# A change to a kernel

A Trainium2 kernel in raw Bass. Each change is traced through the code before it is run; then its result is given, and at the end why.

## The inputs

From the reference program:

~~~python
kernel_name = 'mk_flamingo_gated_d4_seqx_r4_5de89a'
~~~

The reference program's inputs, by name, type and shape:

~~~text
x: float32 [2, 1024, 256]
ctx_1024: float32 [2, 154, 256]
g_xattn: float32 [4]
g_ffn: float32 [4]
L0_xattn_Wq: float32 [256, 256]
L0_xattn_bq: float32 [256]
L0_xattn_Wks: float32 [256, 256]
L0_xattn_bks: float32 [256]
L0_xattn_Wvs: float32 [256, 256]
L0_xattn_bvs: float32 [256]
L0_xattn_Wkc: float32 [256, 256]
L0_xattn_bkc: float32 [256]
L0_xattn_Wvc: float32 [256, 256]
L0_xattn_bvc: float32 [256]
L0_xattn_Wo: float32 [256, 256]
L0_xattn_bo: float32 [256]
L0_ffn_Wg: float32 [256, 8]
L0_ffn_bg: float32 [8]
L0_ffn_W1: float32 [8, 256, 256]
L0_ffn_b1: float32 [8, 256]
L0_ffn_W2: float32 [8, 256, 256]
L0_ffn_b2: float32 [8, 256]
L1_xattn_ln_gamma: float32 [256]
L1_xattn_ln_beta: float32 [256]
L1_xattn_w_q: float32 [256, 1024]
L1_xattn_w_kv: float32 [256, 2048]
L1_xattn_w_out: float32 [1024, 256]
L1_xattn_b_out: float32 [256]
L1_xattn_gate: float32 [1]
L1_ffn_w_gate: float32 [16, 256]
L1_ffn_w1_e: float32 [16, 128, 256]
L1_ffn_w3_e: float32 [16, 128, 256]
L1_ffn_w2_e: float32 [16, 256, 128]
L1_ffn_w1_s: float32 [256, 256]
L1_ffn_w3_s: float32 [256, 256]
L1_ffn_w2_s: float32 [256, 256]
L2_xattn_Wq: float32 [256, 256]
L2_xattn_bq: float32 [256]
L2_xattn_Wk: float32 [256, 256]
L2_xattn_bk: float32 [256]
L2_xattn_Wv: float32 [256, 256]
L2_xattn_bv: float32 [256]
L2_xattn_Wp: float32 [256, 256]
L2_xattn_bp: float32 [256]
L2_ffn_wqkv: float32 [2, 256, 1536]
L2_ffn_q_scale: float32 [2, 64]
L2_ffn_k_scale: float32 [2, 64]
L2_ffn_wo: float32 [2, 512, 256]
L2_ffn_ln_g: float32 [2, 256]
L2_ffn_ln_b: float32 [2, 256]
L2_ffn_w1: float32 [2, 256, 1364]
L2_ffn_b1: float32 [2, 1364]
L2_ffn_w2: float32 [2, 682, 256]
L2_ffn_b2: float32 [2, 256]
L3_ffn_gate_w: float32 [1024, 256]
L3_ffn_up_w: float32 [1024, 256]
L3_ffn_down_w: float32 [256, 1024]
L3_ffn_s_in: float32 [1]
L3_ffn_s_in_down: float32 [1]
~~~

## The kernel

This version passes the check below. Parts that the changes do not touch are left out, as marked.

~~~python
from contextlib import ExitStack
from itertools import zip_longest
import numpy as np
import concourse.bass as bass
from concourse import mybir
F32 = mybir.dt.float32
BF16 = mybir.dt.bfloat16
I32 = mybir.dt.int32
F32R = mybir.dt.float32r
ALU = mybir.AluOpType
ACT = mybir.ActivationFunctionType
AX = mybir.AxisListType
P = 128
D = 256
C = D // P
B, S = 2, 1024
NTOK = B * S
T = NTOK // P
G = 4
GT = T // G
GN = NTOK // G
SC = 154
# ... lines 23 to 28 stand in the diff
PASSES = [(0, 0), (0, 1), (1, 0)]
class Steps:
    def __init__(self, eng, sem):
        self.eng, self.sem, self.n = eng, sem, 0
    def __call__(self, ins):
        self.n += 1
        return ins.then_inc(self.sem, 1)
    def settle(self):
        if self.n:
            self.eng.wait_ge(self.sem, self.n)
# ... lines 39 to 43 left out
    def sb(self, ctx, name, shape, dt=F32):
        self.names += 1
        return ctx.enter_context(self.nc.sbuf_tensor(f"{name}_{self.names}", shape, dt))
    def sem(self, ctx, name):
        self.names += 1
        s = self.nc.alloc_semaphore(f"{name}_{self.names}")
        ctx.callback(self.ended.append, s)
        return s
# ... lines 52 to 55 left out
class RowStats:
# ... lines 57 to 60 left out
    def take(self, v, step, src, tiles):
        for t in tiles:
            step(v.bn_stats(self.st[:, t, :], src[:, t, :]))
        step.settle()
        for t in tiles:
            step(v.bn_aggr(self.mv[:, t, :], self.st[:, t, :]))
    def root_table(self, act):
        act.activation(self.warm[:, 1:2], self.warm[:, 0:1], ACT.Sqrt)
def layer_norm(net, src, xT, again=False, keep=None, gain=None, shift=None, after=None, arrived=None, taken=True):
    nc = net.nc
    shared = (4, 9, 14) if xT is not None else range(1, T, 2)
    with ExitStack() as ctx:
# ... lines 73 to 77 left out
        xn = keep if keep is not None else net.sb(ctx, "xn", [P, T, D])
        vec = net.sem(ctx, "ln_vec")
# ... lines 80 to 148 left out
        ins = pe.matmul(out, lhsT(a).bitcast(F32R), rhs(b).bitcast(F32R), start=start and n == 0,
                        stop=stop and n == len(PASSES) - 1, skip_group_check=True)
    return ins
def upper(v, dst, src):
    return v.tensor_copy(dst.bitcast(F32R), src)
def rest(engine, dst, src, up_part):
    return engine.tensor_tensor(dst.bitcast(F32R), src, up_part, ALU.subtract)
def feed_forward(net, xT, y, units, func, gate, down, value=None, gbias=None, vbias=None, select=None,
                 route=None, init=None, scale=None, rows=False, then=None, beside=None, landed=None, masks=None, masks_landed=None, fetch=()):
    nc = net.nc
    U = len(units)
    N = G * U
    NH = 3
    AHEAD = 3
    NW = AHEAD + 2
    any_mul = value is not None or route is not None
    with ExitStack() as ctx:
# ... lines 166 to 168 left out
        two = lambda name, shape: [net.sb(ctx, f"{name}_{part}", shape) for part in ("upper", "rest")]
        h_parts = two("hidden", [P, NH, GN])
        x_parts = two("x", [P, 2, C, GN])
        w_parts = two("weights", [P, NW, 3, C * P])
# ... lines 173 to 181 left out
        up_done = net.sem(ctx, "up_done")
# ... lines 183 to 190 left out
        vec = net.sem(ctx, "ff_vec")
# ... lines 192 to 309 left out
        def _(v):
# ... lines 311 to 319 left out
            def take(g):
                v.wait_ge(down_done, (g + 1) * U)
                for k in range(GT // 2):
                    t = g * GT + 2 * k
                    ins = v.scalar_tensor_tensor(
                        y[:, t:t + 2, :].rearrange("p t d -> p (t d)"), net.ps[:, Y + k, :],
                        1.0 if scale is None else scale, y[:, t:t + 2, :].rearrange("p t d -> p (t d)"),
                        ALU.mult, ALU.add)
                ins.then_inc(y_done, 1)
                if then is None and not rows:
                    return
                v.wait_ge(y_done, g + 1)
                if then is not None:
                    x, factor = then
                    for t in range(g * GT, (g + 1) * GT, 2):
                        xs, ys = (ap[:, t:t + 2, :].rearrange("p t d -> p (t d)") for ap in (x, y))
                        step(v.scalar_tensor_tensor(xs, ys, factor, xs, ALU.mult, ALU.add))
                    step.settle()
                net.rows.take(v, step, y if then is None else x, range(g * GT, (g + 1) * GT))
            def hidden(i):
# ... lines 340 to 367 left out
                rest(v, h_parts[1][0:m, hb, :], dst, h_parts[0][0:m, hb, :]).then_inc(hidden_ready, 1)
# ... lines 369 to 383 left out
def tensor_logits(net, pe, xT, wg, done):
    for c in range(C):
        for g in range(G):
            ins = pe.matmul(net.ps[32 * g:32 * g + 32, 0, :], wg[:, c, :], xT[:, c, g * GN:(g + 1) * GN],
                            start=c == 0, stop=c == C - 1, skip_group_check=True)
# ... lines 389 to 398 stand in the diff
    with ExitStack() as ctx:
        sb = lambda name, shape, dt=F32: net.sb(ctx, name, shape, dt)
        two = lambda name, shape: [sb(f"{name}_{part}", shape) for part in ("upper", "rest")]
# ... lines 402 to 404 left out
        chosen, ones = sb("chosen_bf16", [P, T, E], BF16), sb("ones_bf16", [P, 1], BF16)
# ... lines 406 to 417 stand in the diff
        counted, counts_ready, placed, pick_turned, init_ready, init_done, init_taken = (
            sem(n) for n in ("counted", "counts", "placed", "pick_turned", "init_ready", "init_done", "init_taken"))
        slots_ready, expert_ready, turned, x_upper, x_split, w_upper, w_split = (
            sem(n) for n in ("slots", "expert", "turned", "x_upper", "x_split", "w_upper", "w_split"))
# ... lines 422 to 431 stand in the diff
        def _(sp):
            def load(i):
                if i >= NX:
                    sp.wait_ge(turned, i - NX + 1)
                sp.dma_start(xs[:, i % NX], rows(slots_x, i)).then_inc(x_in[i % NX], 16)
# ... lines 437 to 440 left out
            for i in range(NX):
                load(i)
            for i in range(NB):
                if i + NX < NB:
                    load(i + NX)
# ... lines 446 to 451 stand in the diff
                pe.wait_ge(x_in[i % NX], 16 * (i // NX + 1))
                if i >= len(XB):
                    pe.wait_ge(x_split, i - len(XB) + 1)
# ... lines 455 to 459 left out
            def up(i):
# ... lines 461 to 464 left out
                for u in range(2):
# ... lines 466 to 472 stand in the diff
                pe.wait_ge(hidden_ready, i + 1)
# ... lines 474 to 510 left out
            pe.wait_ge(init_taken, 2 * G)
# ... lines 512 to 521 left out
        def _(act):
            experts = {}
            def weights_upper(i):
                experts[i] = act.value_load(expert[0:1, i:i + 1], min_val=0, max_val=E - 1)
                if i >= NW:
                    act.wait_ge(down_done, i - NW + 1)
                act.copy(w_parts[0][:, i % NW, :].bitcast(F32R),
# ... lines 529 to 537 stand in the diff
            act.copy(same[:], w("same")).then_inc(consts_ready, 1)
            act.wait_ge(logits_done, 1)
            act.activation(lgT[:], net.ps[:, 0, :], ACT.Identity, bias=const("L0_bg")).then_inc(lgT_ready, 1)
            act.wait_ge(counted, 1)
            act.copy(counts[:], net.ps[:, 3, 0:1].broadcast_to([P, P])).then_inc(counts_ready, 1)
            act.wait_ge(pick_turned, 1)
            act.copy(pickT[:], net.ps[:, 0, :]).then_inc(init_ready, 1)
            act.wait_ge(expert_ready, 1)
            act.wait_ge(w.landed, 16)
# ... lines 547 to 550 left out
            for i in range(NB):
                act.wait_ge(up_done, i + 1)
                if i >= 2:
                    act.wait_ge(hidden_ready, i - 1)
                for u in range(2):
                    at = slice(u * BLOCK, (u + 1) * BLOCK)
                    ins = act.activation(h[:, i % 2, at], net.ps[:, GATE + i % 2, at], ACT.Gelu,
                                         bias=b1[:, bass.ds(experts[i], 1), u])
                ins.then_inc(act_done, 1)
# ... lines 560 to 572 stand in the diff
            for i in range(NB):
                e = pool.value_load(expert[0:1, i:i + 1], min_val=0, max_val=E - 1)
                pool.wait_ge(w_upper, i + 1)
                for u in range(2):
                    at = slice(512 * u, 512 * (u + 1))
# ... lines 578 to 589 stand in the diff
            def do(ins):
                step(ins)
# ... lines 592 to 598 stand in the diff
                if i >= NH:
                    v.wait_ge(down_done, i - NH + 1)
                do(upper(v, h_parts[0][:, i % NH, :], h[:, i % 2, :]))
                rest(v, h_parts[1][:, i % NH, :], h[:, i % 2, :], h_parts[0][:, i % NH, :]).then_inc(hidden_ready, 1)
            def take_y(i):
                v.wait_ge(down_done, i + 1)
                if i >= NY:
                    v.wait_ge(stored[i % NY], 16 * (i // NY))
                v.tensor_copy(yb[:, i % NY, :], net.ps[:, Y + i % 2, :]).then_inc(y_taken, 1)
# ... lines 608 to 635 left out
            v.tensor_copy(slots[:], slot[:]).then_inc(slots_ready, 1)
# ... lines 637 to 640 left out
            for g in range(G):
                v.wait_ge(init_done, g + 1)
                for k in range(2):
                    t = g * GT + 2 * k
                    xk = x[:, t:t + 2, :].rearrange("p t d -> p (t d)")
                    v.scalar_tensor_tensor(xk, net.ps[:, Y + 2 * (g % 2) + k, :], scale, xk, ALU.mult, ALU.add)\
                        .then_inc(init_taken, 1)
            for i in range(2):
                rest_x(i)
            for i in range(NB):
                hidden(i)
                if i + 2 < NB:
                    rest_x(i + 2)
# ... lines 654 to 667 stand in the diff
        E, GR = 16, 4
        self.row_half = row_half
        self.net, self.xT, self.wg, self.rank_row = net, xT, wg, rank
        sb = lambda name, shape, dt=F32: net.sb(ctx, name, shape, dt)
# ... lines 672 to 681 left out
        self.key = sb("keys_of_order", [P, T, E])
        self.tot = sb("total", [P, T])
        self.w = sb("weights", [P, T, E])
        self.rest = sb("rest", [P, T, E])
        self.part = sb("part_bf16", [P, T, E], BF16)
# ... lines 687 to 695 left out
        self.vec = net.sem(ctx, "route_vec")
# ... lines 697 to 701 left out
        net = self.net
# ... lines 703 to 710 left out
    def choose(self, v):
        E, GR = 16, 4
        step = Steps(v, self.vec)
        sc, best, pair, rank, low, top = self.sc, self.best, self.pair, self.rank, self.low, self.top
        w, part, parts, rest_, tot = self.w, self.part, self.parts, self.rest, self.tot
# ... lines 716 to 779 left out
        net = self.net
        pe.wait_ge(self.parts_ready, 1)
        for half in range(G // 2):
# ... lines 783 to 792 left out
def linear_attention(net, xT, x, w, tg, lw):
    nc = net.nc
    H, HD = 16, 16
# ... lines 796 to 812 left out
        sem = lambda name: net.sem(ctx, f"la_{name}")
# ... lines 814 to 822 left out
        vec = sem("vec")
# ... lines 824 to 1065 left out
BLK = 16
QITEM = 1024
# ... lines 1068 to 1094 left out
def quantised_ffn(net, x, w, cv, tg, gsc, out, stored):
    nc = net.nc
    I = QITEM
    IC = I // P
    NB = QITEM // BLK
    NX, NW = G, 6
# ... lines 1101 to 1106 left out
    with ExitStack() as ctx:
        sb = lambda name, shape, dt=F32: net.sb(ctx, name, shape, dt)
        sem = lambda name: net.sem(ctx, f"qf_{name}")
        xn = sb("xn", [P, T, D])
        layer_norm(net, x, None, keep=xn)
# ... lines 1112 to 1115 left out
        wq = sb("weights_q", [P, 3, 2, QITEM], BF16)
# ... lines 1117 to 1142 left out
        gate_done, up_done, silu_done, up_used, down_done, y_taken = (
            sem("gate"), sem("up"), sem("silu"), sem("up_used"), sem("down"), sem("y"))
        vec, small_steps, value_steps = sem("vec"), sem("small"), sem("values")
        identb = net.identb
        half = lambda bank: net.ps[:, bank, :].bitcast(BF16)
# ... lines 1148 to 1261 left out
            def take(t):
                v.wait_ge(down_done, t // 2 * 2 + 2)
                v.scalar_tensor_tensor(x[:, t, :], net.ps[:, DOWN, t % 2 * D:(t % 2 + 1) * D], fac[:, 2:3], x[:, t, :],
                                       ALU.mult, ALU.add).then_inc(y_taken, 1)
# ... lines 1266 to 1349 left out
        def _(act):
            def silu(t):
# ... lines 1352 to 1354 left out
                act.activation(sg[:, t % 2, :], net.ps[:, GATE:GATE + 2, :].rearrange("p a n -> p (a n)"), ACT.Silu,
                               scale=fac[:, 0:1]).then_inc(silu_done, 1)
# ... lines 1357 to 1375 left out
            def take(n):
                kind, k, _ = items[n]
                act.wait_ge(turned, n + 1)
                bank = half(TURN)
                if kind == "x":
                    ins = act.copy(xqT[:, :, k * GN:(k + 1) * GN], bank.rearrange("p (c n) -> p c n", c=C))
                elif kind == "w" and k[0] < 2:
                    m, c = k
                    ins = act.copy(guT[:, :, m, c * 512:(c + 1) * 512].rearrange("p c (o n) -> p o c n", n=P),
                                   bank.rearrange("p (o c n) -> p o c n", o=4, c=2))
                elif kind == "w":
                    ins = act.copy(dnT[:, :, k[1] * P:(k[1] + 1) * P], bank.rearrange("p (i o) -> p i o", o=P))
                else:
                    if k >= 2:
                        act.wait_ge(down_done, k - 1)
                    ins = act.copy(hqT[:, k % 2, :, :].rearrange("p i n -> p (i n)"), bank)
                ins.then_inc(taken, 1)
# ... lines 1393 to 1414 left out
def three(pe, out, lhsT, rhs, start, stop):
    for n, (a, b) in enumerate(PASSES):
# ... lines 1417 to 1423 stand in the diff
    two = lambda ctx, name, shape: [net.sb(ctx, f"{name}_{part}", shape) for part in ("upper", "rest")]
    with ExitStack() as outer:
        xT = net.sb(outer, "xT", [P, C, NTOK])
        kT = two(outer, "keys", [P, HP, B * SC])
        vv = net.sb(outer, "values", [P, B, H * 64])
        vz = net.sb(outer, "tail_values", [P, B, H, 64])
        wq = two(outer, "wq", [P, C, H * 64])
        wo = two(outer, "wo", [P, HP, D])
        gbo = net.sb(outer, "gated_bias", [P, D])
# ... lines 1433 to 1439 stand in the diff
            wv = two(ctx, "wv", [P, C, H * 64])
# ... lines 1441 to 1447 stand in the diff
            @block.tensor
            def _(pe):
                pe.wait_ge(ctx_ready, 1)
                for hp in range(HP):
                    if hp % 4 == 0:
                        pe.wait_ge(wk_ready, hp // 4 + 1)
                    if hp >= 4:
                        pe.wait_ge(k_taken, hp - 3)
# ... lines 1456 to 1459 left out
                pe.wait_ge(tails_ready, 1)
                pe.wait_ge(wv_ready, 2)
                for n, (b, tail, half) in enumerate(v_items):
                    if n >= 4:
                        pe.wait_ge(v_taken, n - 3)
                    for c in range(C):
                        if tail:
                            lhsT = [p[:, c, b].rearrange("p s n -> p (s n)") for p in ct]
                        else:
                            lhsT = [p[:, c, b * SC:b * SC + P] for p in cx]
                        ins = three(pe, net.ps[:, 4 + n % 4, :], lhsT,
                                    [p[:, c, half * 512:(half + 1) * 512] for p in wv], c == 0, c == C - 1)
# ... lines 1472 to 1477 stand in the diff
                    act.copy(wk[0][:, :, s].bitcast(F32R), w("wk")[:, :, s]).then_inc(wk_upper, 1)
# ... lines 1479 to 1530 stand in the diff
                        ins = v.tensor_copy(vv[:, b, half * 512:(half + 1) * 512], src)
                    else:
                        for i in range(4):
                            r = slice(SEG * i, SEG * i + SEG)
                            mine = lambda ap: ap.rearrange("p (q i) d -> p i q d", i=4)[:, i]
# ... lines 1536 to 1541 stand in the diff
            DU = 2 * U
            SLOT, TB, TAILB, RING = 0, 4, 5, 6
# ... lines 1544 to 1552 left out
            ex = carve([NE, 4, SC])
            pb = carve([NPB, 4 * (P + SEG)])
            qT = two(ctx, "q_pair", [P, 3, GN])
            oT = two(ctx, "oT", [P, HP, GN])
            mn = net.sb(ctx, "row_least", [P, 2, 2, 2])
# ... lines 1558 to 1563 stand in the diff
            vec = sem("vec")
            block = ctx.enter_context(nc.Block())
# ... lines 1566 to 1576 left out
            place = {item: n for n, item in enumerate(ring)}
# ... lines 1578 to 1581 left out
            def _(pe):
                def enter(item):
                    if place[item] >= 2:
                        pe.wait_ge(taken, place[item] - 1)
                def project_q(u, a):
                    g, hp = group(u), (u % QUADS) * 2 + a
# ... lines 1588 to 1594 left out
                def scores(n):
# ... lines 1596 to 1599 left out
                    for a in range(2):
                        hp = (u % QUADS) * 2 + a
# ... lines 1602 to 1623 left out
                def weighted(u, a):
# ... lines 1625 to 1633 left out
                    for e in range(2):
                        h = (u % QUADS) * 4 + 2 * a + e
                        ins = pe.matmul(out[64 * e:64 * e + 64, :], vz[:, b, h, :], tT[:],
                                        start=False, stop=True)
                    ins.then_inc(made, 1)
# ... lines 1639 to 1644 stand in the diff
                        for hp in range(HP):
                            ins = three(pe, out[:, m * D:(m + 1) * D],
# ... lines 1647 to 1652 stand in the diff
                for u in range(U + 2):
                    for d in range(2):
# ... lines 1655 to 1670 left out
            def _(act):
                def take_q(u, a):
                    act.wait_ge(made, place["q", u, a] + 1)
                    act.activation(qT[0][:, qslot(u, a), :].bitcast(F32R), bank(("q", u, a)), ACT.Copy, scale=-0.125)\
                        .then_inc(item_upper, 1)
                def exps(n):
# ... lines 1677 to 1680 left out
                    for h in range(4):
                        a, e = divmod(h, 2)
                        ins = act.activation(ex[:, n % NE, h, :], net.ps[:, SLOT + 2 * s + e, a * SC:(a + 1) * SC],
                                             ACT.Exp, bias=mn[:, s, e, a:a + 1], scale=-1.0,
                                             accum_out=sm[:, n % NE, h:h + 1])
                    ins.then_inc(exped, 1)
# ... lines 1687 to 1692 stand in the diff
                for u in range(U + 2):
                    for d in range(2):
# ... lines 1695 to 1703 left out
                            take_q(u + 1, d)
                net.rows.root_table(act)
# ... lines 1706 to 1711 stand in the diff
                    if n >= NPB:
                        pool.wait_ge(t_done, n - NPB + 1)
                    main = pb[:, n % NPB, 0:4 * P].rearrange("p (h n) -> p h n", h=4)
                    tail = pb[:, n % NPB, 4 * P:].rearrange("p (h n) -> p h n", h=4)[:, :, 0:TAIL]
# ... lines 1716 to 1722 left out
                    if k == 8 and g + 1 < G:
                        pool.wait_ge(x_upper, g + 1)
                        rest(pool, xg[1][:, (g + 1) % 2], whole_x(g + 1), xg[0][:, (g + 1) % 2]).then_inc(x_ready, 1)
            @block.vector
            def _(v):
# ... lines 1728 to 1737 left out
                def take_turned(n):
# ... lines 1739 to 1744 left out
                    if j == GT - 1:
                        if u >= 1:
                            v.wait_ge(made, place["o", u - 1, 1] + 1)
# ... lines 1748 to 1752 left out
                def rest_o(u, a):
                    v.wait_ge(item_upper, uppers["o", u, a] + 1)
                    k = (u % QUADS) * 2 + a
                    rest(v, oT[1][:, k, :], bank(("o", u, a)), oT[0][:, k, :]).then_inc(taken, 1)
                def add_y(g, k):
                    v.wait_ge(made, place["y", g, k] + 1)
# ... lines 1759 to 1761 left out
                    v.scalar_tensor_tensor(xs, bank(("y", g, k)), factor, xs, ALU.mult, ALU.add).then_inc(taken, 1)
                step = Steps(v, vec)
# ... lines 1764 to 1769 stand in the diff
                    for d in range(2):
                        n = u * GT + 2 * d
# ... lines 1772 to 1801 left out
LH, LD = 8, 64
WIN = S // P
def shifted_norm(net, y, hT, gain, shift, after):
# ... lines 1805 to 1807 left out
    with ExitStack() as ctx:
# ... lines 1809 to 1816 left out
        xn = net.sb(ctx, "xn", [P, T, D])
        vec = net.sem(ctx, "sn_vec")
# ... lines 1819 to 1831 left out
        order = [(c, g) for c in range(C) for g in range(G)]
# ... lines 1833 to 1913 left out
    def __init__(self, net, ctx, layer, load=True):
        two = lambda name, shape: [net.sb(ctx, f"{name}_{part}", shape) for part in ("upper", "rest")]
# ... lines 1916 to 1945 left out
def local_heads(net, b, y, lw, qT, kT, vv):
    nc = net.nc
    HD = LH * LD
    HP = LH // 2
    NB, NSP, LAG = 3, 2, 2
    HALF = LD // 2
    with ExitStack() as ctx:
        two = lambda name, shape: [net.sb(ctx, f"{name}_{part}", shape) for part in ("upper", "rest")]
# ... lines 1954 to 1958 left out
        sem = lambda s: net.sem(ctx, f"heads_{s}")
        y_turned, h_upper, h_ready, h_first = sem("y_turned"), sem("h_upper"), sem("h_ready"), sem("h_first")
        qkv_done, squared, ss_ready, sd_ready, inv_ready = sem("qkv"), sem("sq"), sem("ss"), sem("sd"), sem("inv")
        parts, added, rotated, turned, upper_out, rest_out, v_out, vec = (
            sem("parts"), sem("added"), sem("rot"), sem("turned"), sem("upper_out"), sem("rest_out"), sem("v_out"), sem("vec"))
# ... lines 1964 to 2098 left out
def local_attend(net, b, y, lw, qT, kT, vv):
    nc = net.nc
    N = 2 * WIN
    NPB = 4
# ... lines 2103 to 2105 left out
        two = lambda name, shape: [net.sb(ctx, f"{name}_{part}", shape) for part in ("upper", "rest")]
# ... lines 2107 to 2111 left out
        sem = lambda s: net.sem(ctx, f"local_{s}")
# ... lines 2113 to 2259 left out
def local_attention(net, y, lw):
    HD = LH * LD
    with ExitStack() as ctx:
        two = lambda name, shape: [net.sb(ctx, f"{name}_{part}", shape) for part in ("upper", "rest")]
        qT = two("qT", [P, LH // 2, S])
        kT = two("keysT", [P, LH // 2, S])
# ... lines 2266 to 2269 left out
def local_ffn(net, y, w, then=None, beside=None):
# ... lines 2271 to 2281 left out
def joint_attention(net, x, tg, arrived, constants, clear_slots):
    nc = net.nc
    H, HD = 16, 16
# ... lines 2285 to 2293 left out
    QT = S // P
    two = lambda ctx, name, shape: [net.sb(ctx, f"{name}_{part}", shape) for part in ("upper", "rest")]
    head = lambda u: (u // H, u % H)
    with ExitStack() as outer:
# ... lines 2298 to 2310 left out
        def stack(sp, u, stacked=stacked):
# ... lines 2312 to 2322 left out
        with ExitStack() as ctx:
# ... lines 2324 to 2347 left out
            XB, IB, VB = 0, 4, 0
# ... lines 2349 to 2461 left out
        with ExitStack() as ctx:
            NPB, STEPS, AHEAD = 4, NK // 2, 6
# ... lines 2464 to 2647 left out
                pool.tensor_scalar(gbo[:], w_out("bo"), tg, None, ALU.mult).then_inc(bias_ready, 1)
# ... lines 2649 to 2713 left out
            wo_upper, wo_ready = sem("wo_upper"), sem("wo_ready")
# ... lines 2715 to 2777 left out
                def add(g):
                    for k in range(2 * g, 2 * g + 2):
                        v.wait_ge(projected, k + 1)
                        xk = x[:, 2 * k:2 * k + 2, :].rearrange("p t d -> p (t d)")
                        v.scalar_tensor_tensor(xk, net.ps[:, YB + k % 4, :], tg, xk, ALU.mult, ALU.add)\
                            .then_inc(y_taken, 1)
                        if k > 0:
                            v.wait_ge(y_taken, k)
                            net.rows.take(v, step, x, range(2 * k - 2, 2 * k))
# ... lines 2787 to 2813 left out
class Weights:
    def __init__(self, net, ctx, name, load=True, cut=None):
        self.net = net
        self.dram, where = net.packs[name]
        self.memory = net.sb(ctx, name, [P, self.dram.shape[1]])
        self.landed = net.sem(ctx, f"{name}_landed")
# ... lines 2820 to 2829 left out
    def fetch(self, sp):
# ... lines 2831 to 2841 left out
def gated_layers(nc, x_in, packs, out):
    with ExitStack() as ctx:
        net = Net(nc, ctx)
        net.packs = packs
        net.ps = ctx.enter_context(nc.psum_tensor("psum", [P, 8, 512], F32))
        x = net.sb(ctx, "x_tok", [P, T, D])
        tg = net.sb(ctx, "tanh_gates", [P, 9])
        cross_factor = net.sb(ctx, "cross_factor", [P, 1])
        net.identb = net.sb(ctx, "identity_bf16", [P, P], BF16)
        x_in_done = [net.sem(ctx, f"x_landed{g}") for g in range(G)]
        gates_ready = net.sem(ctx, "gates_ready")
        stored = net.sem(ctx, "stored")
        net.rows = RowStats(net, ctx)
# ... lines 2855 to 2863 left out
        const = Weights(net, ctx, "const")
        net.ident, net.ones, net.ctxT = const("ident"), const("ones"), const("ctxT")
        net.down, net.over, net.up, net.under = const("down"), const("over"), const("up"), const("under")
        def constants():
            with nc.Block() as block:
                @block.scalar
                def _(act):
                    act.wait_ge(const.landed, 16)
                    act.activation(tg[:], const("gates"), ACT.Tanh).then_inc(gates_ready, 1)
                    act.copy(net.identb[:], net.ident)
                @block.tensor
                def _(pe):
                    pe.wait_ge(const.landed, 16)
# ... lines 2877 to 2880 left out
        slots_x = nc.dram_tensor("slots_x", (NB0 * BLOCK, D), F32).ap()
        slots_y = nc.dram_tensor("slots_y", (NB0 * BLOCK, D), F32).ap()
        slots_cleared = net.sem(ctx, "slots_cleared")
        def clear_slots(sp, zeros):
            sp.dma_start(slots_x.rearrange("(n p) d -> p n d", p=P),
                         zeros.unsqueeze(1).broadcast_to([P, NB0 * BLOCK // P, D])).then_inc(slots_cleared, 16)
        joint_attention(net, x, tg[:, 0:1], x_in_done, constants, clear_slots)
# ... lines 2888 to 2901 stand in the diff
            w = Weights(net, st, "L1f", cut=L1F_CUT)
            xT = net.sb(st, "xT", [P, C, NTOK])
            layer_norm(net, x, xT)
            route = RouteTop4(net, st, xT, const("L1_wg"), const("rank16"), const("row_half"))
            feed_forward(net, xT, x, [P] * 18, ACT.Silu,
                         gate=lambda u, g: w("unit")[:, u, 0:C * P].rearrange("p (c n) -> p c n", c=C),
                         value=lambda u, g: w("unit")[:, u, C * P:2 * C * P].rearrange("p (c n) -> p c n", c=C),
                         route=route, masks=w("select"), masks_landed=w.landed,
                         select=lambda u: u if u < 16 else None, down=lambda u, g: w("unit")[:, u, 2 * C * P:],
                         scale=tg[:, 5:6], rows=True, landed=lambda u: w.first if u < 5 else w.landed)
        net.reclaim()
        with ExitStack() as st:
            y = net.sb(st, "y_tok", [P, T, D])
            with ExitStack() as sub:
                lw = LocalWeights(net, sub, 0, load=False)
                with ExitStack() as linear:
                    w = Weights(net, linear, "L2x", load=False)
                    xT = net.sb(linear, "xT", [P, C, NTOK])
# ... lines 2920 to 2971 left out
                xT = net.sb(sub, "xT", [P, C, NTOK])
# ... lines 2973 to 2984 left out
def columns(b, rows=P):
# ... lines 2986 to 2988 left out
        part = b[i * rows:(i + 1) * rows]
# ... lines 2990 to 3012 left out
    tile, which = np.arange(P) // 8, np.arange(P) % 8
# ... lines 3014 to 3020 left out
    ctxT = ctx_.transpose(2, 0, 1).reshape(C, P, B * SC).transpose(1, 0, 2)
# ... lines 3022 to 3090 left out
    half = np.arange(0, 64, 2, dtype=np.float32)
# ... lines 3092 to 3144 left out
~~~

## The check

Each version is built for the chip and then run in the instruction-level simulator with its race detector on. The run must end, and the outputs must be finite and agree with the reference within bounds. A version can fail by a data race, a semaphore race, a deadlock, NaN or inf, wrong values, a read of memory that it has not written, or a refusal by the build. The simulator fills memory that was never written with NaN and refuses most reads of bytes that still belong to an earlier tile. The race detector takes semaphore waits and drains, with what follows from them, as order. Queue order serves between TensorE's matmuls and transposes, except in the row-tile case below; on another engine it does not order a compute instruction's write after an earlier compute instruction's read, whatever the distance. It also counts as data races, when nothing orders them, two engines on one PSUM bank and 32-partition quadrant, reads included; two matmuls from different row tiles of one tiling mode into one bank and quadrant; and two Pool instructions in which different Q7 cores both read or both write the same 16 partitions, the cores being counted from each operand's start partition. A wait on an engine's compute instruction covers its earlier compute instructions. Most reads of SBUF or PSUM bytes last written under another tensor's name are refused, padding included.

## Change 1, to the kernel above

~~~diff
--- before.py
+++ after.py
@@ -23,6 +23,7 @@
 CT = [P, SC - P]
 EPS = 1e-5
 BLOCK = 256
+SLOT_TILE = [(n % G) * GT + n // G for n in range(T)]
 NB0 = (NTOK + 8 * (BLOCK - 1)) // BLOCK
 L0F_CUT = 16 + 2 * P + 8 + NB0 + D
 L1F_CUT = 5 * (2 * C * P + D)
@@ -389,10 +390,10 @@
     ins.then_inc(done, 1)
 def by_token(bank):
     return bank.rearrange("p (t e) -> p t e", e=32)
-def one_expert(net, xT, xn, x, w, const, scale, slots_x, slots_y, cleared, fetch):
+def one_expert(net, xT, xn, x, w, const, scale, slots, slots_x, slots_y, cleared, fetch):
     nc = net.nc
     E, NB, H = 8, NB0, BLOCK // P
-    NX, NW, NH, NY = 3, 3, 3, 3
+    NX, NP, NW, NH, NY = 6, 3, 3, 3, 3
     unit = w("unit").rearrange("p (e u) n -> p e (u n)", e=E)
     b1 = w("b1").rearrange("p (e u) -> p e u", e=E)
     XB, GATE, Y = (0, 1, 6), 2, 4
@@ -406,12 +407,11 @@
         tri, tri_t, same = sb("tri_bf16", [P, P], BF16), sb("tri_tiles_bf16", [P, P], BF16), sb("same_bf16", [P, E], BF16)
         counts = sb("counts_bf16", [P, P], BF16)
         need, ends = sb("blocks_needed", [P, E]), sb("block_ends", [P, 2, 2 * E])
-        place, slot, slots = sb("place", [P, T, E]), sb("slot", [P, T]), sb("slots", [P, T], mybir.dt.uint32)
+        place, slot = sb("place", [P, T, E]), sb("slot", [P, T])
         passed, nth, expert = sb("passed", [P, NB, E]), sb("nth", [P, NB]), sb("expert_of_block", [P, NB], I32)
         xs, yb = sb("block_x", [P, NX, H, D]), sb("block_y", [P, NY, H * D])
-        x_parts, w_parts = two("x", [P, NX, C * BLOCK]), two("weights", [P, NW, 4 * BLOCK])
+        x_parts, w_parts = two("x", [P, NP, C * BLOCK]), two("weights", [P, NW, 4 * BLOCK])
         h, h_parts = sb("hidden", [P, 2, 2 * BLOCK]), two("hidden", [P, NH, 2 * BLOCK])
-        yg = xn
         sem = lambda name: net.sem(ctx, f"xb_{name}")
         pick_cleared, consts_ready, logits_done, lgT_ready, lg_turned, pick_ready, chosen_ready = (
             sem(n) for n in ("pick_cleared", "consts", "logits", "lgT", "lg_turned", "pick", "chosen"))
@@ -422,10 +422,8 @@
         up_done, act_done, hidden_ready, down_done, y_taken, vec = (
             sem(n) for n in ("up", "act", "hidden", "down", "y_taken", "vec"))
         scattered = [sem(f"scattered{g}") for g in range(G)]
-        gathered = [sem(f"gathered{g}") for g in range(G)]
         x_in = [sem(f"x_in{k}") for k in range(NX)]
         stored = [sem(f"stored{k}") for k in range(NY)]
-        order = [(n % G) * GT + n // G for n in range(T)]
         rows = lambda dram, i: dram[i * BLOCK:(i + 1) * BLOCK, :].rearrange("(h p) d -> p h d", p=P)
         block = ctx.enter_context(nc.Block())
         @block.sync
@@ -446,6 +444,8 @@
                 sp.wait_ge(y_taken, i + 1)
                 sp.dma_start(rows(slots_y, i), yb[:, i % NY].rearrange("p (h d) -> p h d", h=H))\
                     .then_inc(stored[i % NY], 16)
+            for k in range(NY):
+                sp.wait_ge(stored[k], 16 * len(range(k, NB, NY)))
         @block.tensor
         def _(pe):
             def turn(i):
@@ -466,7 +466,7 @@
                     for c in range(C):
                         ins = products(pe, net.ps[:, GATE + i % 2, u * BLOCK:(u + 1) * BLOCK],
                                        lambda a: w_parts[a][:, i % NW, 512 * u + c * P:512 * u + (c + 1) * P],
-                                       lambda a: x_parts[a][:, i % NX, c * BLOCK:(c + 1) * BLOCK],
+                                       lambda a: x_parts[a][:, i % NP, c * BLOCK:(c + 1) * BLOCK],
                                        u == 0 and c == 0, c == C - 1)
                 ins.then_inc(up_done, 1)
             def down_mm(i):
@@ -529,9 +529,9 @@
                          unit[:, bass.ds(experts[i], 1), :].rearrange("p o n -> p (o n)")).then_inc(w_upper, 1)
             def take_x(i):
                 act.wait_ge(turned, i + 1)
-                if i >= NX:
-                    act.wait_ge(up_done, i - NX + 1)
-                act.copy(x_parts[0][:, i % NX, :].bitcast(F32R), net.ps[:, XB[i % len(XB)], :]).then_inc(x_upper, 1)
+                if i >= NP:
+                    act.wait_ge(up_done, i - NP + 1)
+                act.copy(x_parts[0][:, i % NP, :].bitcast(F32R), net.ps[:, XB[i % len(XB)], :]).then_inc(x_upper, 1)
             act.wait_ge(w.first, 16)
             act.copy(tri[:], w("tri"))
             act.copy(tri_t[:], w("tri_t"))
@@ -560,13 +560,12 @@
                 if i + 2 < NB:
                     take_x(i + 2)
                     weights_upper(i + 2)
-            net.rows.root_table(act)
         @block.gpsimd
         def _(pool):
             pool.memset(pick[:], 0.0).then_inc(pick_cleared, 1)
             pool.wait_ge(cleared, 16)
             pool.wait_ge(slots_ready, 1)
-            for n, t in enumerate(order):
+            for n, t in enumerate(SLOT_TILE):
                 pool.indirect_dma_start(slots_x, bass.IndirectOffsetOnAxis(slots[:, n:n + 1], 0), xn[:, t, :], None)\
                     .then_inc(scattered[n // GT], 16)
             pool.wait_ge(expert_ready, 1)
@@ -578,12 +577,6 @@
                     ins = rest(pool, w_parts[1][:, i % NW, at],
                                unit[:, bass.ds(e, 1), at].rearrange("p o n -> p (o n)"), w_parts[0][:, i % NW, at])
                 ins.then_inc(w_split, 1)
-            for k in range(NY):
-                pool.wait_ge(stored[k], 16 * len(range(k, NB, NY)))
-            for n in sorted(range(T), key=lambda n: order[n]):
-                t = order[n]
-                pool.indirect_dma_start(yg[:, t, :], None, slots_y, bass.IndirectOffsetOnAxis(slots[:, n:n + 1], 0))\
-                    .then_inc(gathered[t // GT], 16)
         @block.vector
         def _(v):
             step = Steps(v, vec)
@@ -592,7 +585,7 @@
                 step.settle()
             def rest_x(i):
                 v.wait_ge(x_upper, i + 1)
-                rest(v, x_parts[1][:, i % NX, :], net.ps[:, XB[i % len(XB)], :], x_parts[0][:, i % NX, :])\
+                rest(v, x_parts[1][:, i % NP, :], net.ps[:, XB[i % len(XB)], :], x_parts[0][:, i % NP, :])\
                     .then_inc(x_split, 1)
             def hidden(i):
                 v.wait_ge(act_done, i + 1)
@@ -654,14 +647,6 @@
                 if i > 0:
                     take_y(i - 1)
             take_y(NB - 1)
-            v.wait_ge(init_taken, 2 * G)
-            for g in range(G):
-                v.wait_ge(gathered[g], 16 * GT)
-                for t in range(g * GT, (g + 1) * GT, 2):
-                    xk, yk = (ap[:, t:t + 2, :].rearrange("p t d -> p (t d)") for ap in (x, yg))
-                    step(v.scalar_tensor_tensor(xk, yk, scale, xk, ALU.mult, ALU.add))
-                step.settle()
-                net.rows.take(v, step, x, range(g * GT, (g + 1) * GT))
 class RouteTop4:
     turn_at = 1
     def __init__(self, net, ctx, xT, wg, rank, row_half):
@@ -1417,7 +1402,7 @@
         ins = pe.matmul(out, lhsT[a].bitcast(F32R), rhs[b].bitcast(F32R), start=start and n == 0,
                         stop=stop and n == len(PASSES) - 1, skip_group_check=True)
     return ins
-def cross_attention(net, x, factor, w):
+def cross_attention(net, x, factor, w, slots, slots_y, scale):
     nc = net.nc
     HP, H, QUADS = 8, 16, 4
     TAIL, SEG = SC - P, 32
@@ -1433,7 +1418,6 @@
         xg = two(outer, "x_group", [P, 2, C, GN])
         whole_x = lambda g: xT[:, :, g * GN:(g + 1) * GN]
         with ExitStack() as ctx:
-            layer_norm(net, x, xT, again=True, gain=w("gain"), shift=w("shift"), after=w)
             cx = two(ctx, "context", [P, C, B * SC])
             ct = two(ctx, "context_tails", [P, C, B, 4, SEG])
             wk = two(ctx, "wk", [P, C, H * 64])
@@ -1441,7 +1425,9 @@
             sem = lambda s: net.sem(ctx, f"ckv_{s}")
             ctx_upper, ctx_ready, tails_ready = sem("ctx_upper"), sem("ctx_ready"), sem("tails")
             wk_upper, wk_ready, wv_upper, wv_ready = sem("wk_upper"), sem("wk_ready"), sem("wv_upper"), sem("wv_ready")
-            wq_upper, wo_upper, cleared, x_upper = sem("wq_upper"), sem("wo_upper"), sem("cleared"), sem("x_upper")
+            wq_upper, cleared, tails_upper, tails_cleared = sem("wq_upper"), sem("cleared"), sem("tails_upper"), sem("tails_cleared")
+            gathered, vec = [sem(f"gathered{g}") for g in range(G)], sem("vec")
+            yg = xT[:].rearrange("p c n -> p (c n)").rearrange("p (t d) -> p t d", d=D)
             k_made, k_upper, k_taken, v_made, v_taken = sem("k_made"), sem("k_upper"), sem("k_taken"), sem("v_made"), sem("v_taken")
             v_items = [(b, tail, half) for b in range(B) for tail in range(2) for half in range(2)]
             block = ctx.enter_context(nc.Block())
@@ -1472,6 +1458,13 @@
                     ins.then_inc(v_made, 1)
             @block.scalar
             def _(act):
+                def tails(part, src):
+                    for c in range(C):
+                        ins = act.copy(part[:, c, :, :, 0:TAIL].bitcast(F32R),
+                                       src[:, c, :].rearrange("p (b n) -> p b n", b=B)[:, :, P:SC]
+                                       .unsqueeze(2).broadcast_to([P, B, 4, TAIL]))
+                    return ins
+                act.wait_ge(w.landed, 16)
                 act.copy(cx[0][:].bitcast(F32R), net.ctxT).then_inc(ctx_upper, 1)
                 for i in range(2):
                     s = slice(i * 512, (i + 1) * 512)
@@ -1479,52 +1472,30 @@
                 for i in range(2):
                     s = slice(i * 512, (i + 1) * 512)
                     act.copy(wv[0][:, :, s].bitcast(F32R), w("wv")[:, :, s]).then_inc(wv_upper, 1)
-                act.copy(wq[0][:].bitcast(F32R), w("wq")).then_inc(wq_upper, 1)
+                act.wait_ge(tails_cleared, 1)
+                tails(ct[0], cx[0])
+                act.wait_ge(ctx_ready, 1)
+                tails(ct[1], cx[1]).then_inc(tails_ready, 1)
                 for hp in range(HP):
                     act.wait_ge(k_made, hp + 1)
                     act.copy(kT[0][:, hp, :].bitcast(F32R), net.ps[:, hp % 4, 0:B * SC]).then_inc(k_upper, 1)
-                act.copy(wo[0][:].bitcast(F32R), w("wo")).then_inc(wo_upper, 1)
+                act.copy(wq[0][:].bitcast(F32R), w("wq")).then_inc(wq_upper, 1)
+                act.copy(wo[0][:].bitcast(F32R), w("wo"))
+                net.rows.root_table(act)
             @block.gpsimd
             def _(pool):
-                for part in ct:
-                    ins = pool.memset(part[:], 0.0)
-                ins.then_inc(cleared, 1)
-                pool.wait_ge(ctx_ready, 1)
-                pool.wait_ge(cleared, 1)
-                for part, src in zip(ct, cx):
-                    for c in range(C):
-                        ins = pool.tensor_copy(part[:, c, :, :, 0:TAIL].bitcast(F32R),
-                                               src[:, c, :].rearrange("p (b n) -> p b n", b=B)[:, :, P:SC]
-                                               .unsqueeze(2).broadcast_to([P, B, 4, TAIL]))
-                ins.then_inc(tails_ready, 1)
-                pool.memset(vz[:], 0.0).then_inc(cleared, 1)
-                pool.wait_ge(wv_upper, 2)
-                s = slice(512, 1024)
-                rest(pool, wv[1][:, :, s], w("wv")[:, :, s], wv[0][:, :, s]).then_inc(wv_ready, 1)
-                pool.tensor_scalar(gbo[:], w("bo"), factor, None, ALU.mult)
+                for n in sorted(range(T), key=lambda n: SLOT_TILE[n]):
+                    t = SLOT_TILE[n]
+                    pool.indirect_dma_start(yg[:, t, :], None, slots_y, bass.IndirectOffsetOnAxis(slots[:, n:n + 1], 0))\
+                        .then_inc(gathered[t // GT], 16)
                 pool.wait_ge(wq_upper, 1)
                 rest(pool, wq[1][:], w("wq"), wq[0][:])
-                pool.wait_ge(wo_upper, 1)
-                rest(pool, wo[1][:], w("wo"), wo[0][:])
+                pool.tensor_scalar(gbo[:], w("bo"), factor, None, ALU.mult)
             @block.vector
             def _(v):
-                v.wait_ge(ctx_upper, 1)
-                rest(v, cx[1][:], net.ctxT, cx[0][:]).then_inc(ctx_ready, 1)
-                for i in range(2):
-                    s = slice(i * 512, (i + 1) * 512)
-                    v.wait_ge(wk_upper, i + 1)
-                    rest(v, wk[1][:, :, s], w("wk")[:, :, s], wk[0][:, :, s]).then_inc(wk_ready, 1)
-                s = slice(0, 512)
-                v.wait_ge(wv_upper, 1)
-                rest(v, wv[1][:, :, s], w("wv")[:, :, s], wv[0][:, :, s]).then_inc(wv_ready, 1)
-                upper(v, xg[0][:, 0], whole_x(0)).then_inc(x_upper, 1)
-                for hp in range(HP):
-                    v.wait_ge(k_upper, hp + 1)
-                    rest(v, kT[1][:, hp, :], net.ps[:, hp % 4, 0:B * SC], kT[0][:, hp, :]).then_inc(k_taken, 1)
-                v.wait_ge(x_upper, 1)
-                rest(v, xg[1][:, 0], whole_x(0), xg[0][:, 0])
-                v.wait_ge(cleared, 2)
-                for n, (b, tail, half) in enumerate(v_items):
+                step = Steps(v, vec)
+                def value(n):
+                    b, tail, half = v_items[n]
                     v.wait_ge(v_made, n + 1)
                     src = net.ps[:, 4 + n % 4, :]
                     if not tail:
@@ -1536,6 +1507,36 @@
                             ins = v.tensor_copy(mine(vz[r, b, half * 8:half * 8 + 8, :]),
                                                 mine(src[r].rearrange("p (h d) -> p h d", d=64)))
                     ins.then_inc(v_taken, 1)
+                def add(g):
+                    v.wait_ge(gathered[g], 16 * GT)
+                    for t in range(g * GT, (g + 1) * GT, 2):
+                        xk, yk = (ap[:, t:t + 2, :].rearrange("p t d -> p (t d)") for ap in (x, yg))
+                        step(v.scalar_tensor_tensor(xk, yk, scale, xk, ALU.mult, ALU.add))
+                    step.settle()
+                    net.rows.take(v, step, x, range(g * GT, (g + 1) * GT))
+                for part in ct:
+                    ins = v.memset(part[:], 0.0)
+                ins.then_inc(tails_cleared, 1)
+                v.wait_ge(ctx_upper, 1)
+                rest(v, cx[1][:], net.ctxT, cx[0][:]).then_inc(ctx_ready, 1)
+                for i in range(2):
+                    s = slice(i * 512, (i + 1) * 512)
+                    v.wait_ge(wk_upper, i + 1)
+                    rest(v, wk[1][:, :, s], w("wk")[:, :, s], wk[0][:, :, s]).then_inc(wk_ready, 1)
+                for i in range(2):
+                    s = slice(i * 512, (i + 1) * 512)
+                    v.wait_ge(wv_upper, i + 1)
+                    rest(v, wv[1][:, :, s], w("wv")[:, :, s], wv[0][:, :, s]).then_inc(wv_ready, 1)
+                v.memset(vz[:], 0.0).then_inc(cleared, 1)
+                for hp in range(HP):
+                    v.wait_ge(k_upper, hp + 1)
+                    rest(v, kT[1][:, hp, :], net.ps[:, hp % 4, 0:B * SC], kT[0][:, hp, :]).then_inc(k_taken, 1)
+                v.wait_ge(cleared, 1)
+                for n in range(len(v_items)):
+                    value(n)
+                    if n % 2:
+                        add(n // 2)
+        layer_norm(net, x, xT, again=True, gain=w("gain"), shift=w("shift"))
         with ExitStack() as ctx:
             NE, NPB = 4, 2
             U = G * QUADS
@@ -1558,6 +1559,7 @@
             sm = net.sb(ctx, "row_sum", [P, NE, 4])
             sem = lambda s: net.sem(ctx, f"cross_{s}")
             x_upper, x_ready, made, item_upper, taken = sem("x_upper"), sem("x_ready"), sem("made"), sem("item_upper"), sem("taken")
+            first_upper, first_ready, wo_ready = sem("first_upper"), sem("first_ready"), sem("wo_ready")
             cleared, s_done, least, exped, inv_ready, p_ready = (
                 sem("cleared"), sem("s_done"), sem("least"), sem("exped"), sem("inv"), sem("p_ready"))
             t_done, t_taken, tails_taken, biased = sem("t_done"), sem("t_taken"), sem("tails_taken"), sem("biased")
@@ -1639,6 +1641,8 @@
                 def project_out(g, k):
                     enter(("y", g, k))
                     pe.wait_ge(taken, place["o", g * QUADS + QUADS - 1, 1] + 1)
+                    if g == 0 and k == 0:
+                        pe.wait_ge(wo_ready, 1)
                     out = bank(("y", g, k))
                     for m in range(2):
                         j = 2 * k + m
@@ -1647,6 +1651,7 @@
                                         [p[:, hp, j * P:(j + 1) * P] for p in oT], [p[:, hp, :] for p in wo],
                                         hp == 0 and m == 0, hp == HP - 1)
                     ins.then_inc(made, 1)
+                pe.wait_ge(first_ready, 1)
                 pe.wait_ge(cleared, 1)
                 for a in range(2):
                     project_q(0, a)
@@ -1687,6 +1692,7 @@
                 def take_o(u, a):
                     act.wait_ge(made, place["o", u, a] + 1)
                     act.copy(oT[0][:, (u % QUADS) * 2 + a, :].bitcast(F32R), bank(("o", u, a))).then_inc(item_upper, 1)
+                act.copy(xg[0][:, 0].bitcast(F32R), whole_x(0)).then_inc(first_upper, 1)
                 act.wait_ge(cleared, 1)
                 for a in range(2):
                     take_q(0, a)
@@ -1706,6 +1712,7 @@
             @block.gpsimd
             def _(pool):
                 pool.memset(pb[:], 0.0).then_inc(cleared, 1)
+                rest(pool, wo[1][:], w("wo"), wo[0][:]).then_inc(wo_ready, 1)
                 for n in range(U * GT):
                     g, k = divmod(n, GT * QUADS)
                     pool.wait_ge(inv_ready, n + 1)
@@ -1764,6 +1771,8 @@
                 def rows_of(k):
                     v.wait_ge(taken, place["y", k // 2, k % 2] + 1)
                     net.rows.take(v, step, x, range(2 * k, 2 * k + 2))
+                v.wait_ge(first_upper, 1)
+                rest(v, xg[1][:, 0], whole_x(0), xg[0][:, 0]).then_inc(first_ready, 1)
                 for a in range(2):
                     rest_q(0, a)
                 for u in range(U + 2):
@@ -2888,14 +2897,15 @@
         net.reclaim()
         cross = ExitStack()
         wx = Weights(net, cross, "L1x", load=False)
+        slots = net.sb(cross, "slots", [P, T], mybir.dt.uint32)
         with ExitStack() as st:
             w = Weights(net, st, "L0f", cut=L0F_CUT)
             xT = net.sb(st, "xT", [P, C, NTOK])
             xn = net.sb(st, "xn", [P, T, D])
             layer_norm(net, x, xT, keep=xn)
-            one_expert(net, xT, xn, x, w, const, tg[:, 4:5], slots_x, slots_y, slots_cleared, [wx])
+            one_expert(net, xT, xn, x, w, const, tg[:, 4:5], slots, slots_x, slots_y, slots_cleared, [wx])
         net.reclaim()
-        cross_attention(net, x, cross_factor[:], wx)
+        cross_attention(net, x, cross_factor[:], wx, slots, slots_y, tg[:, 4:5])
         cross.close()
         net.reclaim()
         with ExitStack() as st:
~~~

### Trace

1. The hunks in order.
 - `SLOT_TILE` becomes a module constant of 16 entries.
 - `one_expert` takes `slots` as an argument. `NX` goes from 3 to 6, and a new `NP = 3` indexes `x_parts`.
 - The `yg = xn`, `gathered` and `order` names go.
 - SP gains final waits on `stored`.
 - `up`, `take_x` and `rest_x` index by `NP`.
 - `root_table`, the gathers and the final add leave `one_expert`.
 - `cross_attention` takes `slots, slots_y, scale`, and its `layer_norm` moves behind the key/value block.
 - In that block `yg` views `xT`. ACT builds the tails, Pool gathers, and Vector does both `wv` halves, clears `ct` and `vz`, and adds.
 - The main block gains `first_upper`, `first_ready` and `wo_ready`.
 - The caller allocates `slots` in `cross`.

2. Does the ring of 6 hold? NB0 = (2048 + 2040)//256 = 15.
 - `load(0..5)` need no `turned`. `load(6)` waits for `turned` 1, `load(14)` for 9.
 - In the SP loop, i=0 issues load 6 and then waits for `y_taken` 1. i=8 issues load 14, and i=9 to 14 only store.
 - `turned` 1 needs only block 0 loaded, so no cycle forms.
 - PE waits `x_in[i % NX]` for 16*(i//6+1). Slot 0 serves blocks 0, 6 and 12 with values 16, 32 and 48. Block 6 is loaded only after block 0 was turned, so one DMA per semaphore is in flight.

3. Does `x_parts` with 3 slots stay consistent? `take_x(3)` waits for `up_done` 1, and `take_x(14)` for 12. `rest_x(i)` waits for `x_upper` i+1, which follows that wait. `up` reads `i % NP`. Writer, second writer and reader all use the same modulus.

4. Space in `one_expert`: `xs` grows from 6144 to 12288 bytes.
 - Readable parts: x 16384, `unit` and its cut (8192+551)*4 = 34972, `xT` 16384, `xn` 16384, `xs` 12288.
 - Then `yb` 6144, `x_parts` 12288, `w_parts` 24576, `h` 4096, `h_parts` 12288. These come to 155804.
 - `wx` holds `wk`, `wv`, `wq` and `wo` at 8192 each plus `bo` 1024: 33792 and a little more. That makes about 189600.
 - The limit is about 212992, by the Trainium skill's SBUF page. `const` and the small tiles are only partly printed, so no full total can be formed. An estimate of 15 to 18 KB for them fits, with moderate margin.

5. Is `slots_y` complete before the gathers? SP waits `stored[k] >= 16 * len(range(k, 15, 3))` = 80 for k = 0, 1, 2, five stores each. These are full counts, so all stores have landed when SP reaches the block end. `slots` is written by `v.tensor_copy(slots[:], slot[:])` in the same block, under the same tensor, which lives in `cross`. The block end already carries unsignalled writes to the next block in the passing code (`rest(pool, wo[1][:], ...)` read there by PE), so it orders these too.

6. The gathers. `yg` is 2*2048 = 4096 elements, equal to 16*256.
 - `sorted(range(T), key=...)` visits t = 0..15. For t=0, n=0; for t=1, n=4; for t=15, n=15.
 - Each `gathered[g]` receives four increments of 16, and Vector waits for 64, the full count of everything ever sent to it. Partial completions cannot meet that wait.
 - `xT` has no other accessor in this block. The old `upper(v, xg[0][:, 0], whole_x(0))` is gone, and the new `layer_norm` writes `xT` only after the block.

7. Weights arrival. `after=w` is gone. ACT has `act.wait_ge(w.landed, 16)` before its first `w` read. Vector reads `wk` after `wk_upper` and `wv` after `wv_upper`. Pool reads `wq` and `bo` after `wq_upper`. Gain and shift are read in a later block. Each is covered by what follows from ACT's wait.

8. Deadlock in the key/value block?
 - ACT copies `cx`, `wk`, `wv`, then waits `tails_cleared`, which Vector sends with no wait before it. It then waits `ctx_ready`, which needs only `ctx_upper`.
 - PE's keys need `wk_ready` 1 and 2 from Vector, and from hp=4 `k_taken` 1, which needs `k_upper` from ACT. ACT reaches its key copies after the tails.
 - `wv_ready` reaches 2 from Vector's two halves. Value items 0 to 3 need no `v_taken`, and item 4 needs 1.
 - `add(n // 2)` runs at n = 1, 3, 5, 7 for g = 0..3 and needs only Pool's gathers, which wait on nothing. No cycle.

9. ACT reads its own output: `act.copy(cx[0][:].bitcast(F32R), net.ctxT)`, later `tails(ct[0], cx[0])`. Does a wait order them?
 - `tails_cleared` is sent before Vector waits for `ctx_upper`, so it says nothing of `cx[0]`. `ctx_ready` comes only after the first tails. No semaphore covers this read-after-write.
 - Between them stand four ACT copies, each of C*512 = 1024 elements per partition. The Trainium skill's VectorE page reports staleness only for consecutive instructions, and says one intervening DVE op removes it. Its ScalarE case is the accumulator output used by the next op.
 - The check states that on an engine other than TensorE queue order never covers a write after an earlier read, whatever the distance. It does not say so for a read after a write far behind. This stays the open risk.
 - `tails(ct[1], cx[1])` is covered by `ctx_ready`, and the memset of both `ct` parts by `tails_cleared`.

10. Tail signalling: `tails(ct[1], ...).then_inc(tails_ready, 1)` marks the last ACT copy, and a wait on it covers the earlier ones. ACT reads a zero-step dimension of 4 with shape [P, 2, 4, 26], three free dimensions. The output is SBUF float32r. Legal.

11. `vz`: the Vector memset increments `cleared`. `v.wait_ge(cleared, 1)` stands before the value copies, so the second write is ordered. PSUM: keys use banks 0-3 and values 4-7. Vector reads a key bank only after ACT's `k_upper`, and PE rewrites it after `k_taken`.

12. `add(g)`: each stt is counted by `step`, and `step.settle()` precedes `rows.take`, which settles between `bn_stats` and `bn_aggr`. `st` and `mv` are indexed by t, so groups do not overwrite one another. `x` was last written by Vector's `init_taken` instructions in the former block.

13. Main block: ACT writes `xg[0][:, 0]` and increments `first_upper`. Vector waits it, writes `xg[1][:, 0]`, and increments `first_ready`. PE waits `first_ready` before `project_q`, which covers both parts. Pool writes `wo[1]` with `wo_ready`, and PE waits it at `g == 0 and k == 0` before any read of `wo`. `wo[0]` was written in the earlier block. Pool's memset of `pb` and this `rest` share no bytes. PE's wait on `cleared` is met independently.

14. Weighing. Counts, rings, gathers and the cross-block order all close. The riskiest new access is ACT's read of `cx[0]` in step 9, held only by four intervening ACT instructions. Against a rule that singles out writes after reads, this distance probably serves. Space in `one_expert` is the second, smaller risk. The forecast is a pass, with a data race as the chief alternative.

Verdict before the run: it passes the check (chance of passing: 66 in 100).

### Result

The version failed with a data race.

~~~text
RaceCondition: Single-core race (core 0)
READ(context_upper_221) without proper synchronization with prior op WRITE(context_upper_221) which is Activation instruction #870, but this READ is only synchronized with Activation instructions through #869.
Prior Instruction I-11590 : ACT TensorCopy wait:S[L1x_landed_123]>=16 out=[dt.float32r@context_upper_221_set:[[616, 128], [1, 616]]] in=[dt.float32@const_14_set+779:[[1554, 128], [1, 616]]]  update:S[ckv_ctx_upper_229]++1
Current Instruction I-11596 : ACT TensorCopy wait:S[ckv_tails_cleared_239]>=1 out=[dt.float32r@context_tails_upper_223_set:[[512, 128], [32, 8], [1, 26]]] in=[dt.float32@context_upper_221_set+128:[[616, 128], [154, 2], [0, 4], [1, 26]]] 
~~~

## Trying a fix

Step 9 of the trace found this fault. The message's WRITE, #870, is the ACT copy into `cx[0]` that increments `ckv_ctx_upper`; the READ is `tails(ct[0], cx[0])`, synchronized only through #869. ACT needs its own wait on `ctx_upper`.

~~~diff
--- before.py
+++ after.py
@@ -1473,4 +1473,5 @@
                     s = slice(i * 512, (i + 1) * 512)
                     act.copy(wv[0][:, :, s].bitcast(F32R), w("wv")[:, :, s]).then_inc(wv_upper, 1)
+                act.wait_ge(ctx_upper, 1)
                 act.wait_ge(tails_cleared, 1)
                 tails(ct[0], cx[0])
~~~

`ctx_upper` reaches 1 only from the `cx[0]` copy, so the wait orders both channels' reads and cannot deadlock, since that copy comes earlier in ACT's queue. The `ct[1]` tails keep `ctx_ready`. No tile, semaphore or count is added. The build already passed, so space holds. What remains is a fault hidden behind this one, perhaps in the gathers or in the main block's `wo` read beside the unprinted `carve`; a pass is the likelier result. Chance of passing: 83 in 100.

The patched version failed with a data race.

~~~text
RaceCondition: Single-core race (core 0)
READ(L1x_122) without proper synchronization with prior op WRITE(L1x_122) which is Pool instruction #308, but this READ is only synchronized with Pool instructions through #307.
Prior Instruction I-14610 :  PL Memset out=[dt.float32@L1x_122_set+7072:[[8452, 128], [1, 1280]]] mode=Const constant=0  update:S[cross_cleared_276]++1
Current Instruction I-14611 :  PL TensorTensor out=[dt.float32r@wo_rest_217_set:[[2048, 128], [1, 2048]]] in=[dt.float32@L1x_122_set+6144:[[8452, 128], [1, 2048]], dt.float32@wo_upper_216_set:[[2048, 128], [1, 2048]]] op=AluOpType.subtract  update:S[cross_wo_ready_275]++1
~~~

### A second try, on top of the first

The first cause stands: that race is gone, and one it hid now shows. Both message lines are Pool's in the main block, over `L1x_122`, the weight pack. The memset of `pb` writes elements 7072 to 8351; the next instruction, `rest(pool, wo[1][:], w("wo"), wo[0][:])`, reads 6144 to 8191. So 1120 elements of `w("wo")` are overwritten before they are read, contrary to step 13: `pb` likely comes from the pack through the unprinted `carve`. The change moved that subtraction into this block. `ex`, 2464 elements carved just before `pb`, likely spans 4608 to 7071 and overlaps `wo` too. A wait after the memset would preserve wrong values. The read must finish first; reordering with a wait on `wo_ready` keeps it here, and `cleared` then also guards ACT's `ex` writes.

~~~diff
--- before.py
+++ after.py
@@ -1713,6 +1713,7 @@
             @block.gpsimd
             def _(pool):
+                rest(pool, wo[1][:], w("wo"), wo[0][:]).then_inc(wo_ready, 1)
+                pool.wait_ge(wo_ready, 1)
                 pool.memset(pb[:], 0.0).then_inc(cleared, 1)
-                rest(pool, wo[1][:], w("wo"), wo[0][:]).then_inc(wo_ready, 1)
                 for n in range(U * GT):
                     g, k = divmod(n, GT * QUADS)
~~~

The subtraction now completes before `pb` is cleared, and ACT and PE wait for `cleared` before any score is made, so `ex` is written later still. The subtraction needs only data of the earlier block, so Pool's wait cannot deadlock. No space or semaphore is added. The risk left is an unprinted carved tile that reaches `wo` and is written without `cleared`; the offsets speak against it. A pass is likely. Chance of passing: 86 in 100.

The patched version passed the check.

The pass shows that both added waits and the new order on Pool suffice together; the patched version was not run on a chip. The last patch cures the overwrite. It gives up the overlap that the move to the main block allowed: PE's first `project_q` and ACT's first `take_q` now follow the subtraction through `cleared`, so `pe.wait_ge(wo_ready, 1)` adds nothing. The key/value block, where the kernel had the subtraction, would serve too. `carve` and `ex`'s range remain guesses at left-out lines.

## Why change 1 failed

The first rule comes from the check's text: waits and drains are order, and among compute instructions queue order serves only between TensorE's matmuls and transposes, the row-tile case apart. The run applies it to a read after a write on ACT. In the passing kernel Pool built the tails after `pool.wait_ge(ctx_ready, 1)`, which Vector sent after waiting for `ctx_upper`.

The second fault has another rule: input whose memory is reused has to be read before the new write. In the passing kernel Pool subtracted `wo` in the key/value block, so the block end stood between that read and the memset of `pb`. The check also refuses a write after a read on Pool by queue order alone, so the repair needs its own wait or drain as well as the new order.

On a chip the harm of the first fault is unclear. The Trainium skill's VectorE page measures stale same-engine reads and says that one intervening DVE op removes them; that is a measurement of DVE, and the pair here is on ACT.

The trace in hindsight. Step 9 found the exact pair and the missing semaphore, then read the check too narrowly: "It does not say so for a read after a write far behind." The check lists what counts as order, and among compute instructions grants queue order only between TensorE's matmuls and transposes, the row-tile case apart. The sentence on writes after reads adds to that list's limits and does not free other ACT pairs.

Step 9 gave the skill's "one intervening DVE op" as a measurement and left the pair open. Step 14 went further and let the distance answer for the race detector: "this distance probably serves". The printed code showed `ins.then_inc(tails_cleared, 1)` ahead of `v.wait_ge(ctx_upper, 1)`, so this failure could be derived before the run.

Step 13 claimed that "Pool's memset of `pb` and this `rest` share no bytes". The second run showed the claim false. The lines of `carve` are left out, so the overlap could not be derived from the printed code, but `pb = carve(...)` beside `net.sb(...)` tiles was a reason to hold the claim open.

The numbers of steps 2, 4, 5 and 6 recount correctly: 15 blocks, 155804 bytes for the parts listed, 80 per `stored`, 64 per `gathered`.

To carry over. When work moves from another engine onto the engine that wrote its input, check that a wait or a drain there covers the write's completion, since the old cross-engine wait goes with the move. Under this check, intervening ACT instructions are no substitute for it. When work moves to a later block, check also that nothing there reuses the memory of its input before it is read.
